# A change to a kernel

A Trainium2 kernel in raw Bass. Each change is traced through the code before it is run; then its result is given, and at the end why.

## The reference

~~~python
import numpy as np
import jax
import jax.numpy as jnp
def _softmax(x, axis=-1):
    return jax.nn.softmax(x, axis=axis)
def _gelu(x):
    return jax.nn.gelu(x, approximate=True)
def _silu(x):
    return jax.nn.silu(x)
def _sigmoid(x):
    return jax.nn.sigmoid(x)
def _layernorm(x, axis=-1, eps=1e-5):
    m = jnp.mean(x, axis=axis, keepdims=True)
    v = jnp.var(x, axis=axis, keepdims=True)
    return (x - m) / jnp.sqrt(v + eps)
def _scatter_add(tgt, idx, src, axis=0):
    return tgt.at[idx].add(src)
def _segment_sum(src, seg, n):
    return jax.ops.segment_sum(src, seg, n)
kernel_name = 'mk_adj_resnorm_d1_adj_256_fcae62'
def setup_inputs(seed: int = 0):
    np.random.seed(seed)
    _w = jnp.asarray
    def _rec_inputs():
        import jax
        import jax.numpy as jnp
        _gk = jax.random.key(seed)
        x = -0.0002928 + 1 * jax.random.normal(jax.random.fold_in(_gk, 1), (8, 2048, 256), jnp.float32)
        _a = jax.random.bernoulli(jax.random.fold_in(_gk, 2), 0.015625, (8, 2048, 2048))
        _a = jnp.logical_or(_a, jnp.swapaxes(_a, -1, -2))
        _a = jnp.logical_or(_a, jnp.eye(2048, dtype=bool))
        adj = _a.astype(jnp.int32)
        return x, adj
    x, adj = _rec_inputs()
    def _L0_gnn_setup():
        import jax, jax.numpy as jnp
        import numpy as np
        ALPHA = 0.2
        NEG_INF = -9000000000000000.0
        key = jax.random.key(seed)
        k1, k2, k3, k4 = jax.random.split(key, 4)
        B, N, D = (8, 2048, 256)
        h = jax.random.normal(k1, (B, N, D), dtype=jnp.float32)
        adj = jax.random.randint(k2, (B, N, N), 0, 2, dtype=jnp.int32)
        W = jax.random.normal(k3, (D, D), dtype=jnp.float32) * (1.0 / np.sqrt(D))
        a = jax.random.normal(k4, (2 * D, 1), dtype=jnp.float32) * 0.05
        return {'h': h, 'adj': adj, 'W': W, 'a': a}
    _L0_gnn_all = _L0_gnn_setup()
    _L0_gnn_in = {k: v for k, v in _L0_gnn_all.items() if k in ('W', 'a', )}
    del _L0_gnn_all
    return {
        "x": x,
        "adj": adj,
        "L0_gnn_W": _L0_gnn_in["W"],
        "L0_gnn_a": _L0_gnn_in["a"],
    }
def reference(x, adj, L0_gnn_W, L0_gnn_a):
    import jax
    import jax.numpy as jnp
    def _L0_gnn_ref(h, adj, W, a):
        import jax, jax.numpy as jnp
        import numpy as np
        ALPHA = 0.2
        NEG_INF = -9000000000000000.0
        Wh = jnp.einsum('bnd,od->bno', h, W)
        D = Wh.shape[-1]
        a1, a2 = (a[:D, 0], a[D:, 0])
        s1 = Wh @ a1
        s2 = Wh @ a2
        e = jax.nn.leaky_relu(s1[:, :, None] + s2[:, None, :], negative_slope=ALPHA)
        e = jnp.where(adj > 0, e, NEG_INF)
        attention = jax.nn.softmax(e, axis=-1)
        h_prime = jnp.einsum('bij,bjd->bid', attention, Wh)
        return h_prime
    x = _layernorm(x + _L0_gnn_ref(x, adj, L0_gnn_W, L0_gnn_a), axis=-1)
    return x
_drawn_inputs = setup_inputs
def setup_inputs(seed=0):
    import zlib
    import numpy as np
    out = dict(_drawn_inputs(seed))
    spreads = {}
    factors = {}
    for name, (base, spread) in spreads.items():
        noise = np.random.default_rng([zlib.crc32(name.encode()), seed]).standard_normal(out[name].shape)
        drawn = base * np.exp(spread * noise) if base else spread * noise
        out[name] = jnp.asarray(drawn.astype(out[name].dtype))
    for name, factor in factors.items():
        out[name] = (out[name] * factor).astype(out[name].dtype)
    return out
~~~

## The kernel

This version passes the check below. Parts that the changes do not touch are left out, as marked.

~~~python
import math
from contextlib import ExitStack
import concourse.bass as bass
from concourse import mybir
P = 128
ALPHA = 0.2
NEG_INF = -9.0e15
LN_EPS = 1e-5
SCORE_BOUND = 6.0
VAR_MIN, VAR_MAX = 1e-3, 256.0
XW_SCALE = 64.0
WH_SCALE = XW_SCALE * XW_SCALE
# ... lines 13 to 28 left out
QE, CE, DE = range(3)
NX = 3
# ... lines 31 to 39 left out
def gat_kernel(nc, x, adj, W, a, out):
    B, N, D = x.shape
    KB = D // P
    NT = N // P
    R = 4
    GR = R * P
    GN = N // GR
    TQ = 4
    QC = TQ * P
    DV = D + 1
    NM = NX + D
    NG = NM + 2
    STEPS = B * NT
    GROUPS = B * GN
# ... lines 54 to 57 left out
    s1_dram = nc.dram_tensor("s1_rows", [GROUPS, GR], F32, kind="Internal").ap()
    with ExitStack() as ctx:
        def sb(name, shape, dt=F32):
            return ctx.enter_context(nc.sbuf_tensor(name, shape, dt))
        def psum(name, shape, dt=F32):
            return ctx.enter_context(nc.psum_tensor(name, shape, dt))
        def sem(name):
            return ctx.enter_context(nc.semaphore(name))
        ident = sb("ident", [P, P])
# ... lines 67 to 70 left out
        adj_q = sb("adj_q", [P, TQ, R, QC], I32)
        mask = sb("mask", [P, N])
        w = sb("w", [P, 2, NT, GR])
        s1r = sb("s1r", [P, 2, GR])
        xg = sb("xg", [P, 2, R, D])
        xr = sb("xr", [P, 2, R, D])
        wt_hl = sb("wt_hl", [P, 2, KB, NM], F16)
        xT = sb("xT", [P, 2, 2, KB, P], F16)
        yb = sb("yb", [P, 2, R, D])
        dj = sb("dj", [P, 2])
        qc = sb("qc", [P, STEPS, 2])
        words = sb("words", [P, STEPS, 2])
        down = sb("down", [P, 4, 2])
# ... lines 84 to 91 left out
        code = sb("code", [P, 2, 2 * P], I32)
        bits = sb("bits", [P, 4], I32)
        consts = sb("consts", [P, 6])
        ok = sb("ok", [P, 2, R])
        all_ok = sb("all_ok", [P, 4])
        in_range = sb("in_range", [P, 2, STEPS, 2])
# ... lines 98 to 108 stand in the diff
        ident_ok = sem("ident_ok")
        wt_ps = sem("wt_ps")
        wt_ok = sem("wt_ok")
        consts_ok = sem("consts_ok")
        adj_in = [sem(f"adj_in{i}") for i in range(TQ)]
        x_in = [sem(f"x_in{i}") for i in range(2)]
        x_first = [sem(f"x_first{i}") for i in range(2)]
        xr_in = [sem(f"xr_in{i}") for i in range(2)]
        row_ps = sem("row_ps")
        s1_out = [sem(f"s1_out{i}") for i in range(2)]
        s1_in = [sem(f"s1_in{i}") for i in range(2)]
        stored = [sem(f"stored{i}") for i in range(2)]
        mask_ok = sem("mask_ok")
        folded = sem("folded")
        code_ok = sem("code_ok")
        codeT_ps = sem("codeT_ps")
        edges_ok = sem("edges_ok")
        w_ok = sem("w_ok")
        xT_ps = sem("xT_ps")
        xT_hi_ok = sem("xT_hi_ok")
        xT_ok = sem("xT_ok")
        wt_hi_ok = sem("wt_hi_ok")
        wt_lo_ok = sem("wt_lo_ok")
        wh_ps = sem("wh_ps")
        ext_ok = sem("ext_ok")
        dj_ok = sem("dj_ok")
        hi_ok = sem("hi_ok")
        lo_ok = sem("lo_ok")
        acc_ps = sem("acc_ps")
        words_ok = sem("words_ok")
        y_ok = sem("y_ok")
# ... lines 140 to 169 left out
        hi_chain = sem("hi_chain")
        U0, A0, B0 = 2, 1, 1
        g_x = xg[:, 0, 0]
        g_xT = s1r[:, 0, 0:KB * P].rearrange("p (k n) -> p k n", k=KB)
        g_wh = v[:].rearrange("p b t k d -> p (b t k d)").bitcast(F32)[:, 0:NT * NG].rearrange("p (t d) -> p t d", t=NT)
        g_adj = adj_q[:, 0].rearrange("p r j -> p (r j)")
        g_s2, g_m, g_e = [adj_q[:, i].rearrange("p r j -> p (r j)").bitcast(F32) for i in (1, 2, 3)]
        g_pT = w[:, 0].rearrange("p t q -> p (t q)")[:, 0:N].rearrange("p (t q) -> p t q", t=NT)
        g_xr, g_y, g_sq, g_out = xr[:, 0, 0], yb[:, 0, 0], yb[:, 0, 1], yb[:, 1, 0]
        g_ps_t = acc + [ps_c, ps_e]
        g_s2_dram = s1_dram.rearrange("(b g) c -> b (g c)", b=B)
        word_half = words[:].bitcast(F16).rearrange("p s (k h) -> p s k h", h=2)
        w_half = w[:].bitcast(F16).rearrange("p g t (i h) -> p g t h i", h=2)
        LOW, HIGH = 0, 1
        bytes_of = mask[:].bitcast(U8)
# ... lines 185 to 187 left out
        edge_bytes = ps_e[:].bitcast(U8)
        HI, LO = 0, 1
        block = ctx.enter_context(nc.Block())
        class At:
            def __init__(self, b, gp, gpar, c, par):
# ... lines 193 to 219 stand in the diff
            with nc.allow_non_contiguous_dma("512 words once"):
                sp.dma_start(a_sb[:], a.rearrange("(h c p) one -> p h (c one)", h=2, p=P)).then_inc(w_in, 16)
            def known(*values):
                for value in values:
                    if not isinstance(value, int):
                        sp.compute_val(value)
            def x_rows(X):
                return xf[bass.ds(X * GR, GR), :].rearrange("(c p) d -> p c d", p=P)
            def load_quad(X, c, masks):
                src = adjf[bass.ds(X * GR, GR), c * QC:(c + 1) * QC].rearrange("(p r) j -> p r j", r=R)
# ... lines 230 to 232 left out
            sp.dma_start(xg[:, 0], x_rows(0)).then_inc(x_in[0], 16)
            sp.dma_start(xg[:, 1], x_rows(1)).then_inc(x_in[1], 16)
            for i in range(2):
                sp.dma_start(xr[:, i], x_rows(2 + i)).then_inc(x_first[i], 16)
            for c in range(4):
                load_quad(0, c, 0)
            sp.wait_ge(xT_ps, 4)
            sp.dma_start(xg[:, 0], x_rows(4)).then_inc(x_in[0], 16)
            for c in range(3):
# ... lines 242 to 272 stand in the diff
                        k = b * NT + t
                        rows = xf[bass.ds(k * P, P), :]
                        known(k + 1, rows.offset * 4)
                        sp.wait_ge(g_xT_ps, k + 1)
                        sp.dma_start(g_x, rows).then_inc(g_x_in, 16)
                    row = g_s2_dram[bass.ds(b, 1), :]
                    known((b + 1) * NT + 1, row.offset * 4)
                    sp.wait_ge(g_wh_ok, (b + 1) * NT + 1)
# ... lines 281 to 285 left out
                    with sp.Fori(0, NT) as t:
                        k = b * NT + t
                        rows, arows, orows = xf[bass.ds(k * P, P), :], adjf[bass.ds(k * P, P), :], outf[bass.ds(k * P, P), :]
# ... lines 289 to 295 left out
                sp.wait_ge(g_stored, B * NT * 16 + 16)
            sp.wait_ge(verdict_ok, 1)
# ... lines 298 to 300 left out
        def _(pool):
            nc.gpsimd.memset(ident[:], 0.0).then_inc(ident_zero, 1)
            pool.wait_ge(ident_zero, 1)
            nc.gpsimd.affine_select(out=ident[:], in_=ident[:], compare_op=ALU.not_equal, fill=1.0, base=0,
# ... lines 305 to 324 stand in the diff
                    wait(pool, o_ok, s - 1)
                    wait(pool, pool_chain, s * K + 1)
                    nc.gpsimd.tensor_tensor(rs[:, i:i + 1], ve[:, i:i + 1], consts[:, 1:2], ALU.pow).then_inc(pool_chain, 1)
                    wait(pool, pool_chain, s * K + 2)
# ... lines 329 to 335 stand in the diff
            pe.wait_ge(w_in, 32)
            for kb in range(KB):
                for ob in range(KB):
                    mm = pe.transpose(acc[0][:, kb * D + ob * P:kb * D + (ob + 1) * P],
                                      w_sb[:, ob, kb * P:(kb + 1) * P], ident[:])
            mm.then_inc(acc_ps, A0)
            for kb in range(KB):
                for ob in range(KB):
                    mm = pe.matmul(acc[1][:, 2 * kb:2 * kb + 2], w_sb[:, ob, kb * P:(kb + 1) * P],
# ... lines 345 to 354 stand in the diff
                for i in range(2):
# ... lines 356 to 408 stand in the diff
                with pe.Fori(0, B) as b:
                    with pe.Fori(0, NT) as t:
# ... lines 411 to 417 stand in the diff
                        for kb in range(KB):
                            mm = pe.matmul(ps_w[0][:, 0:NG], g_xT[:, kb, :], wt[:, kb, :],
                                           start=(kb == 0), stop=(kb == KB - 1))
                        mm.then_inc(g_wh_ps, 1)
                    with pe.Fori(0, NT) as t:
                        k = b * NT + t
                        pe.wait_ge(g_p_ok, k + 1)
                        for j in range(NT):
                            mm = pe.transpose(g_ps_t[j // TQ][:, j % TQ * P:(j % TQ + 1) * P],
                                              g_e[:, j * P:(j + 1) * P], ident[:])
                        mm.then_inc(g_pT_ps, 1)
# ... lines 429 to 435 stand in the diff
            with pe.If(pe.value_load(verdict[0:1, 0:1], min_val=0, max_val=1) != 0):
                general()
        @block.scalar
        def _(act):
            act.wait_ge(consts_ok, 13)
            nc.scalar.activation(spare[:, 0:1], consts[:, 0:1], ACT.Exp)
            act.wait_ge(wt_ps, 1)
            nc.scalar.activation(wt[:, :, NX:NM], acc[0][:, 0:KB * D].rearrange("p (k o) -> p k o", k=KB), ACT.Copy)
            sc12 = acc[1][:, 0:2 * KB].rearrange("p (k o) -> p k o", k=KB)
# ... lines 445 to 456 stand in the diff
                group = at.G if last >= 0 else at.G - 1
                k = at.s - back + 1
                wait(act, rs_ok, k)
                nc.scalar.activation(yb[:, slot, c], yb[:, slot, c], ACT.Identity,
                                     bias=nb[:, c % 2:c % 2 + 1], scale=rs[:, c % 2:c % 2 + 1]).then_inc(o_ok, 1)
                if c == 3:
# ... lines 463 to 510 stand in the diff
            def general():
                with act.Fori(0, B * NT) as k:
                    act.wait_ge(g_e_ok, k + 1)
                    nc.scalar.activation(g_e, g_e, ACT.Exp, bias=g_st[:, 1:2],
                                         accum_out=g_st[:, 2:3]).then_inc(g_p_ok, 1)
                    act.wait_ge(g_var_ok, k + 1)
                    nc.scalar.activation(g_st[:, 12:13], g_st[:, 11:12], ACT.Sqrt).then_inc(g_std_ok, 1)
# ... lines 518 to 521 left out
        def _(dve):
# ... lines 523 to 526 left out
            nc.vector.memset(consts[:, 4:5], LOG_Q).then_inc(consts_ok, 1)
            nc.vector.memset(down[:], ROUND_DOWN).then_inc(consts_ok, 1)
            nc.vector.memset(consts[:, 5:6], -0.5).then_inc(consts_ok, 1)
            nc.vector.memset(bits[:, 0:1].bitcast(U8), 1).then_inc(consts_ok, 1)
            for k in range(1, 4):
                nc.vector.memset(bits[:, k:k + 1], k).then_inc(consts_ok, 1)
            for i in range(2):
                nc.vector.memset(ps_w[i][:, NM:NM + 1], WH_SCALE).then_inc(consts_ok, 1)
            nc.vector.memset(ok[:], 1.0).then_inc(stored[0], 16)
# ... lines 536 to 560 stand in the diff
                    i = self.i
                    wait(dve, acc_ps, self.k + A0)
                    self.rd = link(nc.vector.reciprocal(rd[:, i:i + 1], acc[i][:, D:DV]))
                def residual(self):
                    i, at = self.i, self.at
                    if self.c == 0:
                        wait(dve, xr_in[self.slot], 32 * at.b + 16 * at.gp + 16)
                        wait(dve, stored[self.slot], 32 * at.b + 16 * at.gp + 16)
# ... lines 569 to 588 left out
            def first_mask(slot):
                dve.wait_ge(adj_in[slot], 16)
                nc.vector.tensor_scalar(
                    bytes_of[:, slot * QC * R:(slot + 1) * QC * R].rearrange("p (j r) -> p r j", r=R),
                    adj_q[:, slot], 0, 1.0, ALU.is_gt, ALU.mult).then_inc(mask_ok, 1)
            def fold(pair, half):
                wait(dve, mask_ok, pair * 2 + 2)
                nc.vector.scalar_tensor_tensor(out=quarters[:, half, 0::2], in0=quarters[:, half, 1::2],
                                               scalar=bits[:, 1:2], in1=quarters[:, half, 0::2],
                                               op0=ALU.logical_shift_left, op1=ALU.bitwise_or).then_inc(folded, 1)
            def pack(pair, half):
                wait(dve, folded, pair + 1)
                wait(dve, codeT_ps, pair - 1)
                nc.vector.scalar_tensor_tensor(out=code[:, half], in0=quarters[:, half, 2],
                                               scalar=bits[:, 2:3], in1=quarters[:, half, 0],
                                               op0=ALU.logical_shift_left, op1=ALU.bitwise_or).then_inc(code_ok, 1)
            def unpack(c, pair, m):
                wait(dve, codeT_ps, pair + 1)
                wait(dve, w_ok, m)
                for i in range(2):
                    k = c % 2 * 2 + i
                    if k == 0:
                        last = nc.vector.tensor_scalar(edge_words[:, i], codeT[:, c // 2], bits[:, 0:1], None,
                                                       ALU.bitwise_and)
                    else:
                        last = nc.vector.tensor_scalar(edge_words[:, i], codeT[:, c // 2], bits[:, k:k + 1], bits[:, 0:1],
                                                       ALU.logical_shift_right, ALU.bitwise_and)
                last.then_inc(edges_ok, 1)
            def neighbours(c, first):
                wait(dve, words_ok, first + c + 1)
                return link(nc.vector.tensor_scalar(cq[:, c % 2], words[:, bass.ds((first + c) * TQ, TQ), 1],
                                                    1.0, None, ALU.mult))
            def weights(c, m, slot, quad):
                wait(dve, edges_ok, m + 1)
                wait(dve, dve_chain, quad)
                for j in range(TQ):
                    last = nc.vector.scalar_tensor_tensor(out=w[:, slot, c * TQ + j], in0=s1r[:, slot],
                                                          scalar=cq[:, c % 2, j:j + 1],
# ... lines 627 to 655 stand in the diff
                        rows.variance()
# ... lines 657 to 679 stand in the diff
            rows.moments()
            rows.variance()
            rows.check()
            flat = [in_range[:, i].rearrange("p s c -> p (s c)") for i in range(2)]
            nc.vector.memset(ones[:], 1.0).then_inc(ok_all_chain, 1)
            nc.vector.tensor_scalar(in_range[:, 0], qc[:], Q_MAX, None, ALU.is_lt).then_inc(ok_all_chain, 1)
            dve.wait_ge(ok_all_chain, 2)
            nc.vector.scalar_tensor_tensor(out=in_range[:, 1], in0=qc[:], scalar=Q_MIN, in1=in_range[:, 0],
                                           op0=ALU.is_gt, op1=ALU.mult).then_inc(ok_all_chain, 1)
# ... lines 689 to 695 left out
            nc.vector.tensor_scalar(verdict[:], ps_w[0][:, 0:1], P - 0.5, None, ALU.is_lt).then_inc(verdict_ok, 1)
            def general():
                CH = 11
                for i in range(2):
                    dve.wait_ge(stored[i], GROUPS // 2 * 16 + 16)
                for i, free in enumerate((g_xT_ps, g_wh_ok, g_mask_ok, g_res_ok)):
                    nc.vector.memset(g_st[:, i:i + 1], 0.0).then_inc(free, 1)
                nc.vector.memset(g_st[:, 4:5], 0.0).then_inc(g_stored, 16)
                with dve.Fori(0, B) as b:
# ... lines 705 to 711 stand in the diff
                          .then_inc(g_wh_ok, 1)
                    with dve.Fori(0, NT) as t:
                        k = b * NT + t
                        n = [0]
# ... lines 716 to 731 left out
                        nc.vector.tensor_scalar(g_st[:, 1:2], g_st[:, 0:1], -1.0, None, ALU.mult).then_inc(g_e_ok, 1)
                        dve.wait_ge(g_pT_ps, k + 1)
                        for j in range(NT // TQ):
                            cp = nc.vector.tensor_copy(g_pT[:, j * TQ:(j + 1) * TQ].rearrange("p t q -> p (t q)"),
                                                       g_ps_t[j][:])
                        cp.then_inc(g_pT_ok, 1)
                        dve.wait_ge(g_p_ok, k + 1)
# ... lines 739 to 745 stand in the diff
                        link(nc.vector.tensor_scalar(g_st[:, 10:11], g_st[:, 4:5], 1.0 / D, None, ALU.mult))
                        link(nc.vector.tensor_scalar(g_y, g_y, g_st[:, 10:11], None, ALU.subtract))
                        link(nc.vector.scalar_tensor_tensor(out=g_sq, in0=g_y, scalar=1.0 / D, in1=g_y,
                                                            op0=ALU.mult, op1=ALU.mult, accum_out=g_st[:, 5:6]))
                        nc.vector.tensor_scalar(g_st[:, 11:12], g_st[:, 5:6], LN_EPS, None, ALU.add).then_inc(g_var_ok, 1)
# ... lines 751 to 753 left out
                        nc.vector.tensor_scalar(g_out, g_y, g_st[:, 13:14], None, ALU.mult).then_inc(g_y_ok, 1)
# ... lines 755 to 774 left out
~~~

## The check

Each version is built for the chip and then run in the instruction-level simulator with its race detector on. The run must end, and the outputs must be finite and agree with the reference within bounds. A version can fail by a data race, a semaphore race, a deadlock, NaN or inf, wrong values, a read of memory that it has not written, or a refusal by the build. The simulator fills memory that was never written with NaN and refuses most reads of bytes that still belong to an earlier tile. The race detector takes semaphore waits and drains, with what follows from them, as order. Queue order serves between TensorE's matmuls and transposes, except in the row-tile case below; on another engine it does not order a compute instruction's write after an earlier compute instruction's read, whatever the distance. It also counts as data races, when nothing orders them, two engines on one PSUM bank and 32-partition quadrant, reads included; two matmuls from different row tiles of one tiling mode into one bank and quadrant; and two Pool instructions in which different Q7 cores both read or both write the same 16 partitions, the cores being counted from each operand's start partition. A wait on an engine's compute instruction covers its earlier compute instructions. Most reads of SBUF or PSUM bytes last written under another tensor's name are refused, padding included.

## Change 1, to the kernel above

~~~diff
--- before.py
+++ after.py
@@ -98,11 +98,11 @@
         verdict = sb("verdict", [P, 1], I32)
         ones = sb("ones", [P, P])
         g_st = sb("g_st", [P, 16])
-        spare = sb("spare", [P, 4])
+        spare = sb("spare", [P, 5])
         ps_c = psum("ps_c", [P, 512])
         ps_e = psum("ps_e", [P, 512])
         acc = [psum(f"acc{i}", [P, 512]) for i in range(2)]
-        ps_x = psum("ps_x", [P, 512])
+        ps_x = [psum(f"ps_x{i}", [P, 512]) for i in range(2)]
         ps_w = [psum(f"ps_w{i}", [P, 512]) for i in range(2)]
         w_in = sem("w_in")
         ident_zero = sem("ident_zero")
@@ -193,27 +193,19 @@
                 self.b, self.gp, self.gpar, self.c, self.par = b, gp, gpar, c, par
                 self.G = b * GN + gp * 2 + gpar
                 self.s = self.G * 4 + c
-                last = isinstance(b, int) and isinstance(gp, int)
-                G = self.G if last else 0
-                self.main = not (last and self.G < 0)
-                self.after_first = not last or self.s > 0
-                self.proj = not last or G + 4 < GROUPS
-                self.xpose = not last or self.s + 17 < STEPS
-                self.s1_out = not last or -3 <= G < GROUPS - 3
-                self.split = not last or 0 <= G < GROUPS - 1
-                self.row = last and self.s == -11
-                self.first_masks = {-12: 1, -11: 2, -7: 3, -4: 4}.get(self.s) if last else None
-                self.first_fold = {-10: 0, -4: 1}.get(self.s) if last else None
-                self.first_pair = {-9: 0, -3: 1}.get(self.s) if last else None
-                self.first_quad = {-9: 0, -6: 1, -3: 2, -1: 3}.get(self.s) if last else None
-                self.fold = c % 2 == 1 and (not last or TQ <= self.s + 5 < STEPS)
-                self.mask = not last or TQ <= self.s + 7 < STEPS
+                self.after_first = self.s > 0
+                self.proj = self.G + 4 < GROUPS
+                self.xpose = self.s + 17 < STEPS
+                self.s1_out = self.G < GROUPS - 3
+                self.split = self.G < GROUPS - 1
+                self.fold = c % 2 == 1 and self.s + 5 < STEPS
+                self.mask = self.s + 7 < STEPS
         def wait(eng, s, value):
             if not isinstance(value, int) or value > 0:
                 eng.wait_ge(s, value)
-        def run(eng, group):
-            for g in range((B + 1) * GN):
-                group(g // GN - 1, g % GN // 2, g % 2, (g // GN + 1) % 2)
+        def run(group):
+            for g in range(GROUPS):
+                group(g // GN, g % GN // 2, g % 2, g // GN % 2)
         @block.sync
         def _(sp):
             sp.dma_start(w_sb[:], W.rearrange("(c p) k -> p c k", p=P)).then_inc(w_in, 16)
@@ -242,31 +234,25 @@
                 load_quad(1, c, c + 1)
             def group(b, gp, gpar, par):
                 G = b * GN + gp * 2 + gpar
-                static = isinstance(G, int)
-                if not static or -1 <= G < GROUPS - 2:
+                if -1 <= G < GROUPS - 2:
                     src = s1_dram[bass.ds(G + 2, 1), :].broadcast_to([P, GR])
-                    known(src.offset * 4, 32 * b + 16 * gp + 32, G * 4 + 4)
                     wait(sp, s1_out[gpar], 32 * b + 16 * gp + 32)
                     wait(sp, w_ok, G * 4 + 4)
                     sp.dma_start(s1r[:, gpar], src).then_inc(s1_in[gpar], 16)
-                if not static or 0 <= G <= GROUPS - 5:
-                    src = x_rows(min(G + 5, GROUPS - 1) if static else G + 5)
-                    known(G * 4 + 16, src.offset * 4)
+                if 0 <= G < GROUPS - 5:
                     wait(sp, xT_ps, G * 4 + 16)
-                    sp.dma_start(xg[:, (gpar + 1) % 2], src).then_inc(x_in[(gpar + 1) % 2], 16)
+                    sp.dma_start(xg[:, (gpar + 1) % 2], x_rows(G + 5)).then_inc(x_in[(gpar + 1) % 2], 16)
                 for c in range(4):
                     X, slot = (G + 2, 3) if c == 0 else (G + 3, c - 1)
-                    if not static or G >= -1 and X < GROUPS:
+                    if X < GROUPS:
                         load_quad(X, slot, G * 4 + c + 8)
-                    if c == 1 and (not static or -1 <= G < GROUPS - 1):
-                        src = x_rows(G + 1)
-                        known(src.offset * 4, G * 4 + B0)
+                    if c == 1 and G < GROUPS - 1:
                         wait(sp, bn_ok, G * 4 + B0)
-                        if static and G < 1:
+                        if G < 1:
                             sp.wait_ge(xT_ps, G * 4 + 16)
-                        sp.dma_start(xr[:, (gpar + 1) % 2], src).then_inc(xr_in[(gpar + 1) % 2], 16)
-            for g in range((B + 1) * GN):
-                group(g // GN - 1, g % GN // 2, g % 2, (g // GN + 1) % 2)
+                        sp.dma_start(xr[:, (gpar + 1) % 2], x_rows(G + 1)).then_inc(xr_in[(gpar + 1) % 2], 16)
+            group(-1, 1, 1, 1)
+            run(group)
             def general():
                 with sp.Fori(0, B) as b:
                     with sp.Fori(0, NT) as t:
@@ -305,20 +291,20 @@
                                     pattern=[[-1, P]], channel_multiplier=1).then_inc(ident_ok, 1)
             pool.wait_ge(consts_ok, 13)
             K = 3
+            def four_words(X):
+                wait(pool, ext_ok, X * 4 + 4)
+                four = qc[:, bass.ds(X * 4, 4), :]
+                nc.gpsimd.tensor_tensor(word_half[:, bass.ds(X * 4, 4), :, HIGH], four,
+                                        down[:], ALU.mult).then_inc(hi_chain, 1)
+                wait(pool, hi_chain, X + 1)
+                nc.gpsimd.tensor_tensor(word_half[:, bass.ds(X * 4, 4), :, LOW], four,
+                                        word_half[:, bass.ds(X * 4, 4), :, HIGH],
+                                        ALU.subtract).then_inc(words_ok, 1)
             def group(b, gp, gpar, par):
                 for c in range(4):
                     at = At(b, gp, gpar, c, par)
                     if c == 2 and at.proj:
-                        wait(pool, ext_ok, at.G * 4 + 20)
-                        four = qc[:, bass.ds(at.G * 4 + 16, 4), :]
-                        nc.gpsimd.tensor_tensor(word_half[:, bass.ds(at.G * 4 + 16, 4), :, HIGH], four,
-                                                down[:], ALU.mult).then_inc(hi_chain, 1)
-                        wait(pool, hi_chain, at.G + 5)
-                        nc.gpsimd.tensor_tensor(word_half[:, bass.ds(at.G * 4 + 16, 4), :, LOW], four,
-                                                word_half[:, bass.ds(at.G * 4 + 16, 4), :, HIGH],
-                                                ALU.subtract).then_inc(words_ok, 1)
-                    if not at.main:
-                        continue
+                        four_words(at.G + 4)
                     i, s = c % 2, at.s
                     wait(pool, bn_ok, s + 1 + B0)
                     nc.gpsimd.tensor_tensor(ve[:, i:i + 1], mv[:, gpar, c, 1:2], consts[:, 0:1], ALU.add).then_inc(pool_chain, 1)
@@ -329,7 +315,9 @@
                     nc.gpsimd.tensor_tensor(nm[:, i:i + 1], mv[:, gpar, c, 0:1], rs[:, i:i + 1], ALU.mult).then_inc(pool_chain, 1)
                     wait(pool, pool_chain, s * K + 3)
                     nc.gpsimd.tensor_tensor(nb[:, i:i + 1], consts[:, 2:3], nm[:, i:i + 1], ALU.subtract).then_inc(rs_ok, 1)
-            run(pool, group)
+            for X in range(GN):
+                four_words(X)
+            run(group)
         @block.tensor
         def _(pe):
             pe.wait_ge(ident_ok, 1)
@@ -345,10 +333,23 @@
                                    a_sb[:, :, ob], start=(ob == 0), stop=(ob == KB - 1))
             mm.then_inc(wt_ps, 1)
             PARTS = ((0, 0), (1, 0), (0, 1))
-            def x_tile(u, rows=xg):
+            def x_tile(n, u, rows):
                 for kb in range(KB):
-                    mm = pe.transpose(ps_x[:, kb * P:(kb + 1) * P], rows[:, u // 4, u % 4, kb * P:(kb + 1) * P], ident[:])
+                    mm = pe.transpose(ps_x[n % 2][:, kb * P:(kb + 1) * P], rows[:, u // 4, u % 4, kb * P:(kb + 1) * P], ident[:])
                 mm.then_inc(xT_ps, 1)
+            def project(i):
+                for kb in range(KB):
+                    for xp, wp in PARTS:
+                        mm = pe.matmul(ps_w[i][:, 0:NM], xT[:, i, xp, kb, :], wt_hl[:, wp, kb, :],
+                                       start=(kb == 0 and xp + wp == 0), stop=(kb == KB - 1 and wp == 1))
+                mm.then_inc(wh_ps, 1)
+            def aggregate(c, gpar, par, tiles):
+                for t in tiles:
+                    out, rows = acc[c % 2][:, 0:DV], slice(c * P, (c + 1) * P)
+                    pe.matmul(out, w_half[:, gpar, t, HIGH, rows], v[:, par, t, HI, 0:DV], start=(t == 0), stop=False)
+                    pe.matmul(out, w_half[:, gpar, t, HIGH, rows], v[:, par, t, LO, 0:DV], start=False, stop=False)
+                    mm = pe.matmul(out, w_half[:, gpar, t, LOW, rows], v[:, par, t, HI, 0:DV], start=False, stop=(t == NT - 1))
+                return mm
             def code_pair(pair, half, unpacked):
                 wait(pe, code_ok, pair + 1)
                 wait(pe, edges_ok, unpacked)
@@ -356,53 +357,64 @@
                     mm = pe.transpose(ps_c[:, (half * 2 + i) * P:(half * 2 + i + 1) * P],
                                       code[:, half, i * P:(i + 1) * P].bitcast(F32), ident[:])
                 mm.then_inc(codeT_ps, 1)
-            pe.wait_ge(x_in[0], 16)
-            x_tile(0)
-            pe.wait_ge(wt_lo_ok, 1)
+            def first_batch():
+                pe.wait_ge(x_in[0], 16)
+                x_tile(0, 0, xg)
+                x_tile(1, 1, xg)
+                pe.wait_ge(wt_lo_ok, 1)
+                for n in range(NT):
+                    pe.wait_ge(xT_ok, n + 1)
+                    u = n + 2
+                    if u <= NT:
+                        if u % 4 == 0:
+                            wait(pe, *((x_in[1], 16), (x_first[0], 16), (x_first[1], 16), (x_in[0], 32))[u // 4 - 1])
+                        x_tile(u, u % 8, xr if 8 <= u < NT else xg)
+                    wait(pe, lo_ok, n - 1)
+                    project(n % 2)
+                    if n == 5:
+                        pe.wait_ge(words_ok, 1)
+                        for i in range(TQ):
+                            mm = pe.transpose(acc[0][:, i * P:(i + 1) * P], words[:, i, 0:1].broadcast_to([P, P]), ident[:])
+                        mm.then_inc(row_ps, 1)
+                        code_pair(0, 0, 0)
+                    if n in (8, 11, 15):
+                        quad = (8, 11, 15).index(n)
+                        if n == 8:
+                            pe.wait_ge(s1_in[0], 16)
+                        pe.wait_ge(w_ok, quad + 1)
+                        pe.wait_ge(lo_ok, quad * TQ + TQ)
+                        for c in range(2):
+                            aggregate(c, 0, 0, range(quad * TQ, quad * TQ + TQ))
+                    if n == 10:
+                        code_pair(1, 1, 2)
+            first_batch()
             def group(b, gp, gpar, par):
                 for c in range(4):
                     at = At(b, gp, gpar, c, par)
                     s, G, n, m = at.s, at.G, at.s + 16, at.s + 4
-                    if at.split and c % 2 == 0:
-                        code_pair(at.G * 2 + 2 + c // 2, c // 2, m)
+                    if at.split and c % 2 == 0 and s > 0:
+                        code_pair(G * 2 + 2 + c // 2, c // 2, m)
                     if at.xpose or at.proj:
-                        wait(pe, xT_ok, n + 1)
+                        pe.wait_ge(xT_ok, n + 1)
                     if at.xpose:
-                        first = isinstance(n, int) and 2 * TQ <= n + 1 < NT
-                        if c == 3 and isinstance(n, int) and n + 1 < NT:
-                            wait(pe, x_first[n // 4 - 1] if first else x_in[1], 16)
-                        elif c == 3:
-                            wait(pe, x_in[(gpar + 1) % 2], 32 * at.b + 16 * at.gp + 16 * ((gpar + 5) // 2))
-                        x_tile((gpar * 4 + c + 1) % 8, xr if first else xg)
+                        if c == 3:
+                            wait(pe, x_in[(gpar + 1) % 2], 32 * b + 16 * gp + 16 * ((gpar + 5) // 2))
+                        x_tile(n + 1, (gpar * 4 + c + 1) % 8, xg)
                     if at.proj:
-                        wait(pe, lo_ok, n - 1)
-                        for kb in range(KB):
-                            for xp, wp in PARTS:
-                                mm = pe.matmul(ps_w[c % 2][:, 0:NM], xT[:, c % 2, xp, kb, :], wt_hl[:, wp, kb, :],
-                                               start=(kb == 0 and xp + wp == 0), stop=(kb == KB - 1 and wp == 1))
-                        mm.then_inc(wh_ps, 1)
-                    if at.row:
-                        pe.wait_ge(words_ok, 1)
-                        for i in range(TQ):
-                            mm = pe.transpose(acc[0][:, i * P:(i + 1) * P], words[:, i, 0:1].broadcast_to([P, P]), ident[:])
-                        mm.then_inc(row_ps, 1)
-                    if at.first_pair is not None:
-                        code_pair(at.first_pair, at.first_pair, at.first_pair * 2)
-                    if at.main:
-                        wait(pe, y_ok, s - 1 + U0)
-                        out = acc[c % 2][:, 0:DV]
-                        for t in range(NT):
-                            if c == 0 and t % TQ == 0:
-                                wait(pe, w_ok, G * 4 + t // TQ + 1)
-                                wait(pe, lo_ok, at.b * NT + t + TQ)
-                            mm = pe.matmul(out, w_half[:, gpar, t, HIGH, c * P:(c + 1) * P], v[:, par, t, HI, 0:DV],
-                                           start=(t == 0), stop=False)
-                            mm = pe.matmul(out, w_half[:, gpar, t, HIGH, c * P:(c + 1) * P], v[:, par, t, LO, 0:DV],
-                                           start=False, stop=False)
-                            mm = pe.matmul(out, w_half[:, gpar, t, LOW, c * P:(c + 1) * P], v[:, par, t, HI, 0:DV],
-                                           start=False, stop=(t == NT - 1))
-                        mm.then_inc(acc_ps, 1)
-            run(pe, group)
+                        pe.wait_ge(lo_ok, n - 1)
+                        project(c % 2)
+                    wait(pe, y_ok, s - 1 + U0)
+                    for q in range(4):
+                        if s < 2 and q < 3:
+                            continue
+                        if s == 0 and q == 3:
+                            code_pair(2, 0, 4)
+                        if c == 0:
+                            pe.wait_ge(w_ok, G * 4 + q + 1)
+                            pe.wait_ge(lo_ok, b * NT + q * TQ + TQ)
+                        mm = aggregate(c, gpar, par, range(q * TQ, q * TQ + TQ))
+                    mm.then_inc(acc_ps, 1)
+            run(group)
             pe.wait_ge(ok_all, 1)
             pe.matmul(ps_w[0][:, 0:1], ones[:], all_ok[:, 2:3], start=True, stop=True).then_inc(ok_ps, 1)
             def general():
@@ -411,7 +423,7 @@
                         k = b * NT + t
                         pe.wait_ge(g_x_in, (k + 1) * 16)
                         for kb in range(KB):
-                            mm = pe.transpose(ps_x[:, kb * P:(kb + 1) * P], g_x[:, kb * P:(kb + 1) * P], ident[:])
+                            mm = pe.transpose(ps_x[0][:, kb * P:(kb + 1) * P], g_x[:, kb * P:(kb + 1) * P], ident[:])
                         mm.then_inc(g_xT_ps, 1)
                         pe.wait_ge(g_xT_ok, k + 1)
                         pe.wait_ge(g_wh_ok, k + 1)
@@ -429,7 +441,7 @@
                         pe.wait_ge(g_pT_ok, k + 1)
                         pe.wait_ge(g_res_ok, k + 1)
                         for j in range(NT):
-                            mm = pe.matmul(ps_x[:, 0:D], g_pT[:, j, :], g_wh[:, j, NX:NM],
+                            mm = pe.matmul(ps_x[0][:, 0:D], g_pT[:, j, :], g_wh[:, j, NX:NM],
                                            start=(j == 0), stop=(j == NT - 1))
                         mm.then_inc(g_o_ps, 1)
             pe.wait_ge(verdict_ok, 1)
@@ -445,12 +457,39 @@
             for col, h, f in ((QE, 0, ALPHA - 1), (CE, 1, 1 - ALPHA), (DE, 1, ALPHA), (NM + S2, 1, 1.0), (NM + S1, 0, 1.0)):
                 last = nc.scalar.activation(wt[:, :, col:col + 1], sc12[:, :, h:h + 1], ACT.Copy, scale=f)
             last.then_inc(wt_ok, 1)
-            act.wait_ge(xT_ps, 1)
-            nc.scalar.activation(xT[:, 0, 0], ps_x[:, 0:KB * P].rearrange("p (k o) -> p k o", k=KB), ACT.Copy,
-                                 scale=XW_SCALE)\
-              .then_inc(xT_hi_ok, 1)
+            def x_high(n):
+                act.wait_ge(xT_ps, n + 1)
+                wait(act, wh_ps, n - 1)
+                nc.scalar.activation(xT[:, n % 2, 0], ps_x[n % 2][:, 0:KB * P].rearrange("p (k o) -> p k o", k=KB),
+                                     ACT.Copy, scale=XW_SCALE).then_inc(xT_hi_ok, 1)
+            def values(n):
+                i, bank = n % 2, ps_w[n % 2]
+                act.wait_ge(wh_ps, n + 1)
+                wait(act, lo_ok, n - 1)
+                nc.scalar.activation(dj[:, i:i + 1], bank[:, DE:DE + 1], ACT.Exp,
+                                     scale=1 / WH_SCALE, bias=consts[:, 3:4]).then_inc(dj_ok, 1)
+                nc.scalar.activation(qc[:, n], bank[:, QE:CE + 1],
+                                     ACT.Exp, scale=1 / WH_SCALE, bias=consts[:, 4:5]).then_inc(ext_ok, 1)
+                act.wait_ge(dj_ok, n + 1)
+                nc.scalar.activation(v[:, n // NT % 2, n % NT, HI, 0:DV], bank[:, NX:NX + DV], ACT.Identity,
+                                     scale=dj[:, i:i + 1]).then_inc(hi_ok, 1)
+            def store_row(X):
+                act.wait_ge(words_ok, X + 1)
+                with nc.allow_non_contiguous_dma("512 words"):
+                    act.dma_start(s1_dram[bass.ds(X, 1), :].rearrange("o (c p) -> p (o c)", p=P),
+                                  words[:, bass.ds(X * 4, 4), 0]).then_inc(s1_out[X % 2], 16)
+            def mask_quad(q):
+                slot = q % TQ
+                act.wait_ge(adj_in[slot], (q // TQ + 1) * 16)
+                wait(act, code_ok, (q - TQ) // 2 + 1)
+                act.wait_ge(mask_ok, q)
+                nc.scalar.activation(
+                    bytes_of[:, slot * QC * R:(slot + 1) * QC * R].rearrange("p (j r) -> p r j", r=R),
+                    adj_q[:, slot], ACT.Sign, bias=consts[:, 5:6]).then_inc(mask_ok, 1)
+            x_high(0)
             act.wait_ge(wt_ok, 1)
             nc.scalar.activation(wt_hl[:, 0], wt[:, :, 0:NM], ACT.Copy, scale=XW_SCALE).then_inc(wt_hi_ok, 1)
+            x_high(1)
             def normalise(at, back=1):
                 last = at.c - back
                 slot, c = (at.gpar, last) if last >= 0 else (1 - at.gpar, 3)
@@ -463,48 +502,35 @@
                     wait(act, o_ok, k)
                     act.dma_start(outf[bass.ds(group * GR, GR), :].rearrange("(c p) d -> p c d", p=P),
                                   yb[:, slot]).then_inc(stored[slot], 16)
+            def first_batch():
+                for n in range(NT):
+                    if n + 2 <= NT:
+                        x_high(n + 2)
+                    values(n)
+                    if n == 5:
+                        act.wait_ge(row_ps, 1)
+                        nc.scalar.activation(s1r[:, 0], acc[0][:], ACT.Copy).then_inc(s1_in[0], 16)
+                    if n in (8, 12):
+                        store_row(n // 4 - 1)
+                    if n in (5, 8, 12, 14, 15):
+                        mask_quad((5, 8, 12, 14, 15).index(n) + 2)
+            first_batch()
             def group(b, gp, gpar, par):
                 for c in range(4):
                     at = At(b, gp, gpar, c, par)
-                    s, n, i = at.s, at.s + 16, c % 2
-                    t = at.gp * 8 + gpar * 4 + c
-                    bank = ps_w[i]
+                    s, n = at.s, at.s + 16
                     if at.xpose:
-                        wait(act, xT_ps, n + 2)
-                        wait(act, wh_ps, n)
-                        nc.scalar.activation(xT[:, 1 - i, 0], ps_x[:, 0:KB * P].rearrange("p (k o) -> p k o", k=KB),
-                                             ACT.Copy, scale=XW_SCALE).then_inc(xT_hi_ok, 1)
+                        x_high(n + 1)
                     if c == 1 and at.s1_out:
-                        wait(act, words_ok, at.G + 4)
-                        wait(act, s1_in[1 - gpar], 32 * at.b + 16 * at.gp + 16 * ((gpar + 1) // 2) + 16)
-                        with nc.allow_non_contiguous_dma("512 words"):
-                            act.dma_start(s1_dram[bass.ds(at.G + 3, 1), :].rearrange("o (c p) -> p (o c)", p=P),
-                                          words[:, bass.ds(at.G * 4 + 12, 4), 0]).then_inc(s1_out[1 - gpar], 16)
-                    if at.row:
-                        act.wait_ge(row_ps, 1)
-                        nc.scalar.activation(s1r[:, 0], acc[0][:], ACT.Copy).then_inc(s1_in[0], 16)
+                        wait(act, s1_in[1 - gpar], 32 * b + 16 * gp + 16 * ((gpar + 1) // 2) + 16)
+                        store_row(at.G + 3)
                     if at.proj:
-                        wait(act, wh_ps, n + 1)
-                        wait(act, lo_ok, n - 1)
-                        nc.scalar.activation(dj[:, i:i + 1], bank[:, DE:DE + 1], ACT.Exp,
-                                             scale=1 / WH_SCALE, bias=consts[:, 3:4]).then_inc(dj_ok, 1)
-                        nc.scalar.activation(qc[:, bass.ds(n, 1), :].rearrange("p o d -> p (o d)"), bank[:, QE:CE + 1],
-                                             ACT.Exp, scale=1 / WH_SCALE, bias=consts[:, 4:5]).then_inc(ext_ok, 1)
-                        wait(act, dj_ok, n + 1)
-                        vt = v[:, 1 - par, bass.ds(t, 1), :, :].rearrange("p o k d -> p (o k) d")
-                        nc.scalar.activation(vt[:, HI, 0:DV], bank[:, NX:NX + DV], ACT.Identity,
-                                             scale=dj[:, i:i + 1]).then_inc(hi_ok, 1)
+                        values(n)
                     if at.mask:
-                        slot = (c + 3) % TQ
-                        wait(act, adj_in[slot], (at.G + (c + 7) // TQ + 1) * 16)
-                        wait(act, code_ok, at.G * 2 + (c + 3) // 2 + 1)
-                        wait(act, mask_ok, s + 7)
-                        nc.scalar.activation(
-                            bytes_of[:, slot * QC * R:(slot + 1) * QC * R].rearrange("p (j r) -> p r j", r=R),
-                            adj_q[:, slot], ACT.Sign, bias=consts[:, 5:6]).then_inc(mask_ok, 1)
-                    if at.main and at.after_first:
+                        mask_quad(s + 7)
+                    if at.after_first:
                         normalise(at)
-            run(act, group)
+            run(group)
             normalise(At(B - 1, 1, 1, 3, 1), back=0)
             for i in range(2):
                 act.wait_ge(stored[i], GROUPS // 2 * 16 + 16)
@@ -536,25 +562,32 @@
             nc.vector.memset(mv[:], 1.0).then_inc(bn_ok, B0)
             nc.vector.memset(spare[:, 1:2], 0.0).then_inc(stored[1], 16)
             nc.vector.memset(spare[:, 2:3], 0.0).then_inc(y_ok, U0)
+            nc.vector.memset(spare[:, 4:5], 0.0).then_inc(s1_out[0], 16)
             chain = Count()
             def link(ins):
                 ins.then_inc(dve_chain, 1)
                 return chain.add()
-            def x_low(i, k):
-                wait(dve, xT_hi_ok, k + 1)
-                nc.vector.scalar_tensor_tensor(out=xT[:, i, 1],
-                                               in0=ps_x[:, 0:KB * P].rearrange("p (k o) -> p k o", k=KB),
-                                               scalar=XW_SCALE, in1=xT[:, i, 0],
+            def x_low(n):
+                dve.wait_ge(xT_hi_ok, n + 1)
+                nc.vector.scalar_tensor_tensor(out=xT[:, n % 2, 1],
+                                               in0=ps_x[n % 2][:, 0:KB * P].rearrange("p (k o) -> p k o", k=KB),
+                                               scalar=XW_SCALE, in1=xT[:, n % 2, 0],
                                                op0=ALU.mult, op1=ALU.subtract).then_inc(xT_ok, 1)
-            dve.wait_ge(consts_ok, 13)
-            x_low(0, 0)
+            def value_low(n):
+                i, vt = n % 2, v[:, n // NT % 2, n % NT]
+                dve.wait_ge(hi_ok, n + 1)
+                nc.vector.scalar_tensor_tensor(out=vt[:, LO, 0:DV], in0=ps_w[i][:, NX:NX + DV],
+                                               scalar=dj[:, i:i + 1], in1=vt[:, HI, 0:DV],
+                                               op0=ALU.mult, op1=ALU.subtract).then_inc(lo_ok, 1)
+            x_low(0)
             dve.wait_ge(wt_hi_ok, 1)
             nc.vector.scalar_tensor_tensor(out=wt_hl[:, 1], in0=wt[:, :, 0:NM], scalar=XW_SCALE, in1=wt_hl[:, 0],
                                            op0=ALU.mult, op1=ALU.subtract).then_inc(wt_lo_ok, 1)
+            x_low(1)
             class Finish:
                 def __init__(self, at, back=1):
                     last = at.c - back
-                    self.on = at.after_first and at.main
+                    self.on = at.after_first
                     self.slot, self.c = (at.gpar, last) if last >= 0 else (1 - at.gpar, 3)
                     self.at, self.k, self.i = at, at.s - back + 1, self.c % 2
                 def divisor(self):
@@ -627,29 +660,49 @@
                                                           in1=edge_bytes[:, j * GR:(j + 1) * GR],
                                                           op0=ALU.max, op1=ALU.mult)
                 last.then_inc(w_ok, 1)
+            def first_quad(q):
+                quad = neighbours(q, 0)
+                unpack(q, q // 2, q)
+                dve.wait_ge(s1_in[0], 16)
+                weights(q, q, 0, quad)
+            def first_batch():
+                for n in range(NT):
+                    if n + 2 <= NT:
+                        x_low(n + 2)
+                    value_low(n)
+                    if n == 2:
+                        first_mask(0)
+                    if n == 4:
+                        first_mask(1)
+                        fold(0, 0)
+                        pack(0, 0)
+                    if n == 9:
+                        fold(1, 1)
+                        pack(1, 1)
+                    if n == 15:
+                        fold(2, 0)
+                        pack(2, 0)
+                    if n in (5, 8, 12, 15):
+                        first_quad((5, 8, 12, 15).index(n))
+            first_batch()
             def group(b, gp, gpar, par):
-                static = isinstance(b, int) and isinstance(gp, int)
-                G = b * GN + gp * 2 + gpar
                 for c in range(4):
                     at = At(b, gp, gpar, c, par)
-                    s, n, m, i = at.s, at.s + 16, at.s + 4, c % 2
-                    t = at.gp * 8 + gpar * 4 + c
+                    s, n, m = at.s, at.s + 16, at.s + 4
                     rows = Finish(at)
-                    if at.first_masks:
-                        first_mask(at.first_masks - 1)
+                    pair = at.G * 2 + (c + 5) // 2
                     if rows.on:
                         rows.divisor()
                     if at.fold:
-                        fold(at.G * 2 + (c + 5) // 2, (c + 5) // 2 % 2)
+                        fold(pair, pair % 2)
                     if at.xpose:
-                        x_low(1 - i, n + 1)
+                        x_low(n + 1)
                     if at.fold:
-                        pack(at.G * 2 + (c + 5) // 2, (c + 5) // 2 % 2)
+                        pack(pair, pair % 2)
                     if rows.on:
                         rows.residual()
                     if at.split:
-                        first = (at.b + (at.gp if gpar else 0)) * GN if not static else (at.G + 1) // GN * GN
-                        quad = neighbours(c, first)
+                        quad = neighbours(c, (at.G + 1) // GN * GN)
                         unpack(c, at.G * 2 + 2 + c // 2, m)
                     if rows.on:
                         rows.moments()
@@ -657,23 +710,11 @@
                         rows.check()
                     if at.split:
                         if c == 0:
-                            wait(dve, s1_in[1 - gpar], 32 * at.b + 16 * at.gp + 16 * ((gpar + 1) // 2) + 16)
+                            wait(dve, s1_in[1 - gpar], 32 * b + 16 * gp + 16 * ((gpar + 1) // 2) + 16)
                         weights(c, m, 1 - gpar, quad)
                     if at.proj:
-                        vt = v[:, 1 - par, bass.ds(t, 1), :, :].rearrange("p o k d -> p (o k) d")
-                        wait(dve, hi_ok, n + 1)
-                        nc.vector.scalar_tensor_tensor(out=vt[:, LO, 0:DV], in0=ps_w[i][:, NX:NX + DV],
-                                                       scalar=dj[:, i:i + 1], in1=vt[:, HI, 0:DV],
-                                                       op0=ALU.mult, op1=ALU.subtract).then_inc(lo_ok, 1)
-                    if at.first_fold is not None:
-                        fold(at.first_fold, at.first_fold)
-                        pack(at.first_fold, at.first_fold)
-                    if at.first_quad is not None:
-                        quad = neighbours(at.first_quad, 0)
-                        unpack(at.first_quad, at.first_quad // 2, at.first_quad)
-                        wait(dve, s1_in[0], 16)
-                        weights(at.first_quad, at.first_quad, 0, quad)
-            run(dve, group)
+                        value_low(n)
+            run(group)
             rows = Finish(At(B - 1, 1, 1, 3, 1), back=0)
             rows.divisor()
             rows.residual()
@@ -705,7 +746,7 @@
                     with dve.Fori(0, NT) as t:
                         k = b * NT + t
                         dve.wait_ge(g_xT_ps, k + 2)
-                        nc.vector.tensor_copy(g_xT, ps_x[:, 0:KB * P].rearrange("p (k o) -> p k o", k=KB))\
+                        nc.vector.tensor_copy(g_xT, ps_x[0][:, 0:KB * P].rearrange("p (k o) -> p k o", k=KB))\
                           .then_inc(g_xT_ok, 1)
                         dve.wait_ge(g_wh_ps, k + 1)
                         nc.vector.tensor_copy(g_wh[:, bass.ds(t, 1), :].rearrange("p o d -> p (o d)"), ps_w[0][:, 0:NG])\
@@ -739,7 +780,7 @@
                         link(nc.vector.reciprocal(g_st[:, 3:4], g_st[:, 2:3]))
                         dve.wait_ge(g_o_ps, k + 1)
                         dve.wait_ge(g_xr_in, (k + 1) * 16)
-                        nc.vector.scalar_tensor_tensor(out=g_y, in0=ps_x[:, 0:D], scalar=g_st[:, 3:4], in1=g_xr,
+                        nc.vector.scalar_tensor_tensor(out=g_y, in0=ps_x[0][:, 0:D], scalar=g_st[:, 3:4], in1=g_xr,
                                                        op0=ALU.mult, op1=ALU.add, accum_out=g_st[:, 4:5])\
                           .then_inc(g_res_ok, 1)
                         dve.wait_ge(g_res_ok, k + 2)
~~~

### Trace

1. Hunks in order.
 - Tensors: `spare` grows to 5 columns, and `ps_x` becomes two banks.
 - `At` loses its warm-up flags, and `run` covers G = 0..31.
 - SP: `group(-1,1,1,1)`, then `run`. The x load stops at G = 26, and the `known` calls go.
 - Pool: `four_words`, called for X = 0..3 first.
 - PE: `x_tile(n,u,rows)`, `project`, `aggregate`, `first_batch`. Quads 0..2 of steps 0 and 1 are aggregated early into `acc[0]` and `acc[1]`.
 - ACT: helpers and its `first_batch`. Masks 2 and 3 move here, and row 0 is no longer stored.
 - DVE: a memset of `spare[:, 4:5]` adds 16 to `s1_out[0]`, its `consts_ok` wait goes, and it gets a `first_batch`.
 - General path: `ps_x[0]`.

2. Space and constants. The PSUM tensors are ps_c, ps_e, acc×2, ps_x×2 and ps_w×2: 8 banks of 2 KiB, exactly the 16 KiB per partition. SBUF grows by 4 bytes. B=8, GN=4, GROUPS=32, STEPS=128, NT=16.

3. Does `ps_x[n % 2]` get overwritten while being read? Tile u=n+2 is written after `pe.wait_ge(xT_ok, n + 1)`, so `x_low(n)` has finished, and ACT's `x_high(n)` before it. Tiles 0 and 1 use separate fresh banks. In the groups, tile 17 waits for xT_ok 17, which covers tile 16 and so tile 15. Closed.

4. xT slots. `x_high(n)` waits for wh_ps n-1, which is project(n-2). `x_low(n)` follows through xT_hi_ok. First trip: PE does tiles 0 and 1, then waits for wt_lo_ok. ACT does x_high(0), wt_hl, x_high(1), and DVE does x_low(0), wt_hl low, x_low(1). Then PE emits tile 2 and project(0), and x_high(2) needs xT_ps 3 and wh_ps 1, both available before values(0). Last trips: n=14 emits tile 16 and n=15 emits none. Group step 0 waits for xT_ok 17, given by x_low(16) at DVE n=14. No cycle.

5. x sources. u=4 waits for x_in[1] 16, u=8 for x_first[0], u=12 for x_first[1], and u=16 for x_in[0] 32 (row group 4). Slots u%8 give xr[0] for 8..11, xr[1] for 12..15, and xg[0] for 16. SP at G=-1 overwrites xr[0] after xT_ps 12, and at G=0 overwrites xr[1] after xT_ps 16, as required. Tile 20 waits for x_in[1] 32, met by G=0's load of group 5. The last tiles, 124..127, use group 31, loaded at G=26. The dropped load was a duplicate that no wait counts.

6. `ps_w` and `v`. project(n) waits for lo_ok n-1, so value_low(n-2) is done, and with it ACT's three reads before hi_ok. The v half is `n // NT % 2`, and the aggregate uses par = b%2, the same. For n=32 the half was last read by step 15. PE issues that aggregate before project(32), matmuls complete in program order, and ACT waits for wh_ps 33. Closed.

7. Is the removed DVE wait on consts_ok 13 needed for `bits` and column NM of ps_w? `x_low(0)` waits for xT_hi_ok 1, incremented by an ACT instruction issued after `act.wait_ge(consts_ok, 13)`. The order follows through that wait.

8. Masks. DVE gives mask_ok 1 and 2 at n=2 and n=4, ACT q=2 at n=5 (waits for mask_ok 2), q=3 at n=8, and 4, 5, 6 at n=12, 14, 15. For q=2 and 3, `(q - TQ) // 2 + 1` is 0, so that wait is skipped on fresh bytes. q=4 waits for code_ok 1 (n=4), and q=6 for code_ok 2 (n=9). adj_in[0] 32 comes from the load after mask_ok 1, past the DVE's wait for 16. The increments are totally ordered. The Sign form with its uint8 output is the one already used for q≥4.

9. Warm-up codes. PE n=5: words_ok 1 (values(3) through Pool), row transposes, then code_pair(0) with code_ok 1 from DVE n=4. DVE n=5 needs codeT_ps 1 and s1_in[0] 16, and both follow. PE n=10 needs code_ok 2 (DVE n=9) and edges_ok 2 (DVE n=8). DVE n=9 needs mask_ok 4 from ACT n=8, whose store_row(1) needs words_ok 2, from ext_ok 8. DVE n=12 uses codeT_ps 2 and words_ok 3 (ext_ok 12). DVE n=15 packs pair 2 and then does quad 3 with words_ok 4 (ext_ok 16, values(15)). Of `w_ok`, PE at n=15 waits only for 3, from DVE n=12. The waits always point at earlier work.

10. Bank ps_c: could PE write one half while DVE reads the other? code_pair(1) waits for edges_ok 2 after unpacks 0 and 1, and code_pair(2,0,4) waits for edges_ok 4. Unpacks 2 and 3 wait for codeT_ps 2. At step 0 code_pair(2) comes after project(16), while DVE's unpack for m=4 waits for codeT_ps 3 before value_low(16). PE needs only lo_ok 15 there, then lo_ok 16, already given. No deadlock.

11. Early accumulation. acc[0] held the row transposes, and n=8 waits for s1_in[0] 16, the ACT read's own increment. acc[1]'s old reader preceded wt_ok, behind wt_lo_ok. `start=(t == 0)` fires only at quad 0 in each bank, and between quads PE writes only ps_x, ps_w and ps_c, so the has_written bits of acc stay. The Trainium skill's PSUM page limits the clearing to the bank. Quad waits: n=8 w_ok 1/lo_ok 4, n=11 2/8, n=15 3/12. Step 0 adds t=12..15 after w_ok 4 and lo_ok 16, and step 1 adds its own, ordered by the same waits. acc_ps grows only then, so `wait(dve, acc_ps, self.k + A0)` stays right. Step 2 restarts acc[0] after y_ok 3, the residual of step 0.

12. s1 rows. Row 0 goes straight into s1r[0], and no load reads DRAM row 0 since G+2≥1. s1_out[1]: row 1 gives the 16 for G=-1, and row 3 is issued only after s1_in[1] 16. s1_out[0]: memset 16 plus row 2 makes the 32 waited for at G=0. Row 4 waits for s1_in[0] 32, after that wait. Can different increments meet 32? Both are needed, and the memset precedes the DMA through lo_ok. G=0's load into s1r[0] waits for w_ok 4, after the four quads that read it. The DMA page asks that a semaphore be 0 at first DMA use. Only whole multiples of 16 are present, the memset is ordered before the DMA, and the full total is waited for, so the count is not ambiguous.

13. DVE writes after reads in `first_quad`. cq[0] is rewritten at q=2 after unpack(1) waited for w_ok 1, and at step 0 after unpack(3) waited for w_ok 3. ps_e is rewritten after w_ok q. The dj rewrite on ACT waits for lo_ok n-1. Slot 0 of w is rewritten at G=1 after the divisor's acc_ps wait for step 3. All are closed by waits.

14. Pool: four_words(X) waits for ext_ok 4X+4 and hi_chain X+1, and G=0 c=2 continues with X=4. `(G + 1) // GN * GN` gives 0 for G=0 and 4 for G=3. Fold pairs continue 3 (G=0, c=1), then 4. Finish lines 569 to 588 are left out; whether they read a removed attribute is unseen.

15. Weighing: nothing open was found. The riskiest access is the early aggregate into acc[0] at n=8, closed by `pe.wait_ge(s1_in[0], 16)` with w_ok 1 and lo_ok 4. Next is the seeded s1_out[0], closed by the total of 32. The forecast is a pass.

Verdict before the run: it passes the check (chance of passing: 88 in 100).

### Result

The version passed the check. It also gave the right result on a Trainium2 chip.

## Why change 1 passed

A near version failed with a data race:

~~~text
RaceCondition: Single-core race (core 0)
WRITE(spare) without proper synchronization with prior op WRITE(spare) which is Activation instruction #1, but this WRITE is only synchronized with Activation instructions through #0.
Prior Instruction I-10101 : ACT Activation wait:S[consts_ok]>=13 out=[dt.float32@spare_set:[[4, 128], [1, 1]]] in=[dt.float32@consts_set:[[6, 128], [1, 1]], 0, 1, 0] func=ActivationFunctionType.Exp 
Current Instruction I-12221 : DVE Memset out=[dt.float32@spare_set:[[4, 128], [1, 1]]] mode=Const constant=0  update:S[s1_out0]+=16
~~~

From that version to this one:

~~~diff
--- before.py
+++ after.py
@@ -99,5 +99,5 @@
         ones = sb("ones", [P, P])
         g_st = sb("g_st", [P, 16])
-        spare = sb("spare", [P, 4])
+        spare = sb("spare", [P, 5])
         ps_c = psum("ps_c", [P, 512])
         ps_e = psum("ps_e", [P, 512])
@@ -563,5 +563,5 @@
             nc.vector.memset(spare[:, 1:2], 0.0).then_inc(stored[1], 16)
             nc.vector.memset(spare[:, 2:3], 0.0).then_inc(y_ok, U0)
-            nc.vector.memset(spare[:, 0:1], 0.0).then_inc(s1_out[0], 16)
+            nc.vector.memset(spare[:, 4:5], 0.0).then_inc(s1_out[0], 16)
             chain = Count()
             def link(ins):
~~~

The easiest place to break it is the new seed of `s1_out[0]`. Row 0 is no longer stored to DRAM, so `s1_out[0]` lacks one DMA's 16. SP at G = 0 still waits for 32, and `nc.vector.memset(spare[:, 4:5], 0.0).then_inc(s1_out[0], 16)` supplies the missing half, while `store_row(2)` supplies the rest.

The memset also needs a destination that nobody else writes unordered. ACT's warm-up `nc.scalar.activation(spare[:, 0:1], consts[:, 0:1], ACT.Exp)` writes column 0 after `consts_ok` 13, and DVE has waited for nothing that follows that instruction when it reaches the memset.

The near version wrote `spare[:, 0:1]` there. The message names exactly that pair: ACT Activation I-10101 and DVE Memset I-12221, with the memset ordered only through Activation #0. The rule, from the message and the check, is that two engines' writes to the same bytes need a wait chain. Here `sb("spare", [P, 5])` and column 4 make the bytes disjoint; the other printed memsets use columns 1 and 2.

The large moves hold through their own waits. `pe.wait_ge(s1_in[0], 16)` clears `acc[0]` before early aggregation. `start=(t == 0)` opens each accumulation once. `pe.wait_ge(xT_ok, n + 1)` protects the two `ps_x` banks.

The trace in hindsight. The forecast was right. Steps 11 and 12 carry it: the early sums in `acc[0]` and `acc[1]`, and the total of 32 on `s1_out[0]` (memset 16 plus row 2's 16), both recount correctly. The gap is in step 12, which followed the memset's semaphore but not its destination. It did not compare `spare[:, 4:5]` with ACT's write to `spare[:, 0:1]`, the one collision a near run proves real. Step 14's doubt about the left-out Finish lines is settled by the pass: they did not break this version. The simulator pass also settles the absence of deadlock argued in steps 9 and 10; the matching chip output is reported separately.

To carry over. When a change adds a dummy memset only to seed a semaphore, check its destination bytes against every other engine's scratch writes as well as the semaphore total.
